# Order and PSUM accumulate flags of the per-step Q/K projections, their evacuation on ScalarE, and the engine that preloads the ALiBi bias for the transposed scores

A Trainium2 kernel in raw Bass, reviewed for correctness before it was run.

## The reference

~~~python
import numpy as np
import jax
import jax.numpy as jnp
def _softmax(x, axis=-1):
    return jax.nn.softmax(x, axis=axis)
def _gelu(x):
    return jax.nn.gelu(x, approximate=True)
def _silu(x):
    return jax.nn.silu(x)
def _sigmoid(x):
    return jax.nn.sigmoid(x)
def _layernorm(x, axis=-1, eps=1e-05):
    m = jnp.mean(x, axis=axis, keepdims=True)
    v = jnp.var(x, axis=axis, keepdims=True)
    return (x - m) / jnp.sqrt(v + eps)
def _scatter_add(tgt, idx, src, axis=0):
    return tgt.at[idx].add(src)
def _segment_sum(src, seg, n):
    return jax.ops.segment_sum(src, seg, n)
kernel_name = 'mk_xattn_ffn_d1_seqx_r8_4324cc'
def setup_inputs(seed: int=0):
    np.random.seed(seed)
    _w = jnp.asarray
    def _rec_inputs():
        import jax
        import jax.numpy as jnp
        _rk = jax.random.key(seed)
        x = -0.0002928 + 1 * jax.random.normal(jax.random.fold_in(_rk, 1), (16, 128, 128), jnp.float32)
        _lenS = 128 - jax.random.randint(jax.random.fold_in(_rk, 7), (16,), 0, max(1, 128 // 4) + 1, jnp.int32)
        _lenS2 = 128 - jax.random.randint(jax.random.fold_in(_rk, 8), (16,), 0, max(1, 128 // 4) + 1, jnp.int32)
        _ctx_1024P = jax.random.normal(jax.random.fold_in(_rk, 11), (16, 16, 128), jnp.float32)
        _ctx_1024c = jax.random.dirichlet(jax.random.fold_in(_rk, 511), 0.3 * jnp.ones((16,), jnp.float32), (16, 128))
        _ctx_1024t = jnp.einsum('bsk,bkd->bsd', _ctx_1024c, _ctx_1024P)
        _ctx_1024t = _ctx_1024t * jax.lax.rsqrt(jnp.mean(jnp.square(_ctx_1024t)) + 1e-12) * 0.953939
        ctx_1024 = -1.39393e-06 + 0.999914 * (_ctx_1024t + 0.3 * jax.random.normal(jax.random.fold_in(_rk, 611), (16, 128, 128), jnp.float32))
        return (x, ctx_1024)
    x, ctx_1024 = _rec_inputs()
    def _L0_xattn_setup():
        import jax, jax.numpy as jnp
        import numpy as np
        import math
        H = 16
        D = 128
        DH = D // H
        A = 1000.0
        def _alibi_bias(L, dtype):
            hh = jnp.arange(1, H + 1, dtype=jnp.float32)
            m = jnp.exp(-jnp.power(5000.0, (hh - 1.0) / (H - 1.0) * 0.8))
            seq = jnp.arange(L, dtype=jnp.float32)
            dist = jnp.abs(seq[:, None] - seq[None, :])
            bias = m[:, None, None] * jax.nn.softplus(A + dist)
            return bias.astype(dtype)
        key = jax.random.key(seed)
        ks = jax.random.split(key, 11)
        B, L = (2, 256)
        s = 1.0 / math.sqrt(D)
        inp = {'q': jax.random.normal(ks[0], (B, L, D), jnp.float32), 'k': jax.random.normal(ks[1], (B, L, D), jnp.float32), 'v': jax.random.normal(ks[2], (B, L, D), jnp.float32), 'Wq': jax.random.normal(ks[3], (D, D), jnp.float32) * s, 'bq': jnp.zeros((D,), jnp.float32), 'Wk': jax.random.normal(ks[4], (D, D), jnp.float32) * s, 'bk': jnp.zeros((D,), jnp.float32), 'Wv': jax.random.normal(ks[5], (D, D), jnp.float32) * s, 'bv': jnp.zeros((D,), jnp.float32), 'Wo': jax.random.normal(ks[6], (D, D), jnp.float32) * s, 'bo': jnp.zeros((D,), jnp.float32)}
        return inp
    _L0_xattn_all = _L0_xattn_setup()
    _L0_xattn_in = {k: v for k, v in _L0_xattn_all.items() if k in ('Wq', 'bq', 'Wk', 'bk', 'Wv', 'bv', 'Wo', 'bo')}
    del _L0_xattn_all
    def _L0_ffn_setup():
        import jax, jax.numpy as jnp
        import numpy as np
        B, S, D = (2, 256, 128)
        E, K, F = (16, 2, 64)
        FS = 128
        key = jax.random.key(seed)
        ks = jax.random.split(key, 8)
        def w(k, shape, fan_in):
            return jax.random.normal(k, shape, jnp.float32) / np.sqrt(fan_in).astype(np.float32)
        return {'x': jax.random.normal(ks[0], (B, S, D), jnp.float32), 'Wr': w(ks[1], (D, E), D), 'Wg': w(ks[2], (E, D, F), D), 'Wu': w(ks[3], (E, D, F), D), 'Wd': w(ks[4], (E, F, D), F), 'Sg': w(ks[5], (D, FS), D), 'Su': w(ks[6], (D, FS), D), 'Sd': w(ks[7], (FS, D), FS)}
    _L0_ffn_all = _L0_ffn_setup()
    _L0_ffn_in = {k: v for k, v in _L0_ffn_all.items() if k in ('Wr', 'Wg', 'Wu', 'Wd', 'Sg', 'Su', 'Sd')}
    del _L0_ffn_all
    return {'x': x, 'ctx_1024': ctx_1024, 'L0_xattn_Wq': _L0_xattn_in['Wq'], 'L0_xattn_bq': _L0_xattn_in['bq'], 'L0_xattn_Wk': _L0_xattn_in['Wk'], 'L0_xattn_bk': _L0_xattn_in['bk'], 'L0_xattn_Wv': _L0_xattn_in['Wv'], 'L0_xattn_bv': _L0_xattn_in['bv'], 'L0_xattn_Wo': _L0_xattn_in['Wo'], 'L0_xattn_bo': _L0_xattn_in['bo'], 'L0_ffn_Wr': _L0_ffn_in['Wr'], 'L0_ffn_Wg': _L0_ffn_in['Wg'], 'L0_ffn_Wu': _L0_ffn_in['Wu'], 'L0_ffn_Wd': _L0_ffn_in['Wd'], 'L0_ffn_Sg': _L0_ffn_in['Sg'], 'L0_ffn_Su': _L0_ffn_in['Su'], 'L0_ffn_Sd': _L0_ffn_in['Sd']}
def reference(x, ctx_1024, L0_xattn_Wq, L0_xattn_bq, L0_xattn_Wk, L0_xattn_bk, L0_xattn_Wv, L0_xattn_bv, L0_xattn_Wo, L0_xattn_bo, L0_ffn_Wr, L0_ffn_Wg, L0_ffn_Wu, L0_ffn_Wd, L0_ffn_Sg, L0_ffn_Su, L0_ffn_Sd):
    import jax
    import jax.numpy as jnp
    def _L0_xattn_ref(q, k, v, Wq, bq, Wk, bk, Wv, bv, Wo, bo):
        import jax, jax.numpy as jnp
        import numpy as np
        import math
        H = 16
        D = 128
        DH = D // H
        A = 1000.0
        def _alibi_bias(L, dtype):
            hh = jnp.arange(1, H + 1, dtype=jnp.float32)
            m = jnp.exp(-jnp.power(5000.0, (hh - 1.0) / (H - 1.0) * 0.8))
            seq = jnp.arange(L, dtype=jnp.float32)
            dist = jnp.abs(seq[:, None] - seq[None, :])
            bias = m[:, None, None] * jax.nn.softplus(A + dist)
            return bias.astype(dtype)
        B, L, _ = q.shape
        def proj(x, W, b):
            return (x @ W.T + b).reshape(B, L, H, DH).transpose(0, 2, 1, 3)
        Q = proj(q, Wq, bq)
        K = proj(k, Wk, bk)
        V = proj(v, Wv, bv)
        scores = jnp.einsum('bhid,bhjd->bhij', Q, K) / math.sqrt(DH)
        scores = scores + _alibi_bias(L, scores.dtype)[None]
        attn = jax.nn.softmax(scores, axis=-1)
        x = jnp.einsum('bhij,bhjd->bhid', attn, V)
        x = x.transpose(0, 2, 1, 3).reshape(B, L, D)
        return x @ Wo.T + bo
    def _L0_ffn_ref(x, Wr, Wg, Wu, Wd, Sg, Su, Sd):
        import jax, jax.numpy as jnp
        import numpy as np
        B, S, D = (2, 256, 128)
        E, K, F = (16, 2, 64)
        FS = 128
        b, s, d = x.shape
        T = b * s
        xf = x.reshape(T, d)
        shared = jax.nn.silu(xf @ Sg) * (xf @ Su) @ Sd
        probs = jax.nn.softmax(xf @ Wr, axis=-1)
        topk_p, topk_i = jax.lax.top_k(probs, K)
        n_exp = Wr.shape[1]
        cw = jnp.zeros((T, n_exp), x.dtype).at[jnp.arange(T)[:, None], topk_i].add(topk_p)
        def step(acc, ew):
            wg, wu, wd, c = ew
            y = jax.nn.silu(xf @ wg) * (xf @ wu) @ wd
            return (acc + y * c[:, None], None)
        routed, _ = jax.lax.scan(step, jnp.zeros_like(xf), (Wg, Wu, Wd, cw.T))
        return (routed + shared).reshape(b, s, d)
    x = x + _L0_xattn_ref(_layernorm(x, axis=-1), ctx_1024, ctx_1024, L0_xattn_Wq, L0_xattn_bq, L0_xattn_Wk, L0_xattn_bk, L0_xattn_Wv, L0_xattn_bv, L0_xattn_Wo, L0_xattn_bo)
    x = x + _L0_ffn_ref(_layernorm(x, axis=-1), L0_ffn_Wr, L0_ffn_Wg, L0_ffn_Wu, L0_ffn_Wd, L0_ffn_Sg, L0_ffn_Su, L0_ffn_Sd)
    return x
_drawn_inputs = setup_inputs
def setup_inputs(seed=0):
    import zlib
    import numpy as np
    out = dict(_drawn_inputs(seed))
    spreads = {'L0_xattn_bq': (0.0, 0.1),
     'L0_xattn_bk': (0.0, 0.1),
     'L0_xattn_bv': (0.0, 0.1),
     'L0_xattn_bo': (0.0, 0.1)}
    factors = {}
    for name, (base, spread) in spreads.items():
        noise = np.random.default_rng([zlib.crc32(name.encode()), seed]).standard_normal(out[name].shape)
        drawn = base * np.exp(spread * noise) if base else spread * noise
        out[name] = jnp.asarray(drawn.astype(out[name].dtype))
    for name, factor in factors.items():
        out[name] = (out[name] * factor).astype(out[name].dtype)
    return out
~~~

## The kernel before

This version failed with a data race:

~~~text
PsumBankConflict: PSUM bank conflict (core 0): Activation READ(ps_st1) and the earlier PE WRITE(ps_st1) both use PSUM bank 3, partitions 0-31, and nothing orders them: the earlier instruction is PE instruction #206 and engine Activation is only synchronized with PE instructions through #205. Two engines may not access one 2048-byte PSUM bank within the same 32-partition quadrant at the same time, reads included and whether or not their bytes overlap (here partitions 0-127 on PE and 0-127 on Activation): the bank is one single-ported RAM per partition and the hardware does not arbitrate. On trn2 the NEFF runs to completion and NRT reports TRAINIUM_NC_ERROR_TYPE_PSUM_COLLISION (NRT_EXEC_COMPLETED_WITH_ERR, code 1004), a colliding read can return corrupted data and a colliding Activation or DVE write is mostly dropped; measured for every pairing of a PE write, an Activation read or write and a DVE read or write in one block, clean across quadrants and across banks. Order the two with a semaphore wait, or put them on different banks. (neuron-cc's scheduler fences such pairs, in a pass concourse does not run; Tile serializes the accesses to each PSUM bank.)
Prior Instruction I-610 :  PE Matmult wait:S[xT_sb]>=3 out=[dt.float32@ps_st1_set:[[512, 128], [1, 256]]] in=[dt.float32@xnT_set:[[256, 128], [1, 256]], dt.float32@wT_set:[[512, 128], [1, 128]]] start_tensor_calc=False stop_tensor_calc=True tile_size=(128, 128) tile_position=(0, 0)  update:S[q_mm]++1
[cut]
~~~

Parts that the change does not touch are left out, as marked.

~~~python
from contextlib import ExitStack
import numpy as np
import concourse.bass as bass
from concourse import mybir
F32 = mybir.dt.float32
F32R = mybir.dt.float32r
F16 = mybir.dt.float16
BF16 = mybir.dt.bfloat16
ALU = mybir.AluOpType
ACT = mybir.ActivationFunctionType
AX_X = mybir.AxisListType.X
P = 128
H, DH = 16, 8
HG = 4
NHG = H // HG
NB = 2
T = NB * P
E, FE = 16, 64
NCH = E * FE // P + 1
SHARED = NCH - 1
PAIRS = SHARED // 2
EPS = 1e-5
BIAS_A = 1000.0
BIAS_SCALE = 16384.0
SPLIT_SLOPES = 7
SMALL_SLOPES = 4
SROWS = 4 * DH
ZROWS = 96
AROWS = ZROWS + 2
ER = 32 + E
# ... lines 31 to 42 left out
def xattn_moe_kernel(nc, x, ctxT, wqkvoT, bqk, bv, bo, wgT, wuT, wd, wr, c_ident, c_dist, c_select, out):
    NG = x.shape[1] // NB
# ... lines 45 to 50 left out
    with stack:
        def sb(name, shape, dt=F32):
            return stack.enter_context(nc.sbuf_tensor(name, shape, dt))
        def psum(name, shape):
            return stack.enter_context(nc.psum_tensor(name, shape, F32))
        def sem(name):
            return stack.enter_context(nc.semaphore(name))
        x_all = sb("x_all", [P, NG * NB, P])
        x1_all = sb("x1_all", [P, NG * NB, P])
        wT = sb("wT", [P, 4, P])
        bqk_sb = sb("bqk_sb", [P, 2])
        bv_rep, bo_rep = sb("bv_rep", [P, P]), sb("bo_rep", [P, P])
# ... lines 63 to 72 left out
        slope_small = sb("slope_small", [P, SMALL_SLOPES, P], BF16)
        bias_T = sb("bias_T", [P, 2, HG * P])
        neg_half, eps_sb = sb("neg_half", [P, NB]), sb("eps_sb", [P, NB])
        ctx_all = sb("ctx_all", [P, NG * T])
        ctx_g = sb("ctx_g", [P, T])
        stats1, mv1 = sb("stats1", [P, NB, 6]), sb("mv1", [P, NB, 2])
        ve1, rstd1 = sb("ve1", [P, NB]), sb("rstd1", [P, NB])
        xn, xnT = sb("xn", [P, NB, P]), sb("xnT", [P, T])
        qk_parts = sb("qk_parts", [P, 2, 2, T], F16)
        stacks_sb = sb("stacks_sb", [AROWS, 2, 2, H, T], F16)
# ... lines 83 to 111 left out
        qk_dram = nc.dram_tensor("qk_dram", [2, 5, P, T], F16, kind="Internal").ap()
        cw_dram = nc.dram_tensor("cw_dram", [NG, E, T], F32, kind="Internal").ap()
        ps_s = [psum("ps_s0", [P, 512]), psum("ps_s1", [P, 512])]
        ps_st = [psum("ps_st0", [P, 512]), psum("ps_st1", [P, 512])]
        ps_pv = psum("ps_pv", [P, 512])
        def scores_bank(a, g):
            return ps_st[g % 2 if at_start(a) else (g + 1) % 2]
        ps_up = [psum("ps_up0", [P, 2, T]), psum("ps_up1", [P, 2, T])]
        ps_m = psum("ps_m", [P, 512])
        ps_nm = ps_pv[0:2 * H, T:T + P // 2].bitcast(F16)
        ps_qk, ps_v, ps_k0 = ps_st[1], ps_s[1][:, 0:T], ps_s[0][:, 0:T]
        ps_x2T, ps_lg, ps_cwT = ps_st[0][:, 0:T], ps_st[0][:, T:T + NB * E], ps_pv[0:E, 0:T]
        ps_xT = ps_st[0][:, T:2 * T]
        ps_bias = (ps_up[0][:].rearrange("p k t -> p (k t)"), ps_m[:])
        ps_dn, ps_aT, ps_o = ps_m[:, 0:T], ps_m[:, T:T + P], ps_m[:, T + P:2 * T]
        ps_spread = [bank[:, i * T:(i + 1) * T] for bank in (ps_s[0], ps_s[1], ps_st[1], ps_st[0]) for i in range(2)]
        s_x, s_wqkvo, s_small, s_ident, s_dist, s_wg, s_wu, s_wd, s_x_rest, s_ctx_rest = (
            sem(n) for n in ("s_x", "s_wqkvo", "s_small", "s_ident", "s_dist", "s_wg", "s_wu", "s_wd", "s_x_rest",
# ... lines 130 to 133 left out
        wd_half, dve_setup, act_setup = sem("wd_half"), sem("dve_setup"), sem("act_setup")
        xT_mm, q_mm, k_mm, v_mm, s_mm, nm_mm, st_mm, pv_mm, pvT_mm, aT_mm, o_mm, x2T_mm, lg_mm, cwT_mm, up_mm, dn_mm = (
            sem(n) for n in ("xT_mm", "q_mm", "k_mm", "v_mm", "s_mm", "nm_mm", "st_mm", "pv_mm", "pvT_mm", "aT_mm", "o_mm",
                             "x2T_mm", "lg_mm", "cwT_mm", "up_mm", "dn_mm"))
        xT_sb, qkhi_sb, nm_sb, exp_sb, pvev_sb, aT_sb, x2hi_sb, lexp_sb, cwT_sb, tanh_sb = (
            sem(n) for n in ("xT_sb", "qkhi_sb", "nm_sb", "exp_sb", "pvev_sb", "aT_sb", "x2hi_sb", "lexp_sb", "cwT_sb",
                             "tanh_sb"))
        st1_sb, mv1_sb, xn_sb, qklo_sb, v_sb, max_sb, nh_sb, ns_sb, rden_sb, attn_sb, x1_sb, st2_sb, mv2_sb, x2n_sb = (
# ... lines 142 to 150 left out
        bias_mm, bias_sb = sem("bias_mm"), sem("bias_sb")
        seed0_sb, seed1_sb, seeds_sb = sem("seed0_sb"), sem("seed1_sb"), sem("seeds_sb")
        nmr2_sb, minus_sb, hv_sb = sem("nmr2_sb"), sem("minus_sb"), sem("hv_sb")
        zero_sb, dve_pads, act_pads, pool_pads = (
            sem(n) for n in ("zero_sb", "dve_pads", "act_pads", "pool_pads"))
        ROUTE = 6
# ... lines 157 to 165 left out
        def _(sp):
            def write_parts(p, buf):
                if not (at_start(p) or (isinstance(p, int) and p == 1)):
                    sp.wait_ge(st_mm, 2 * NHG * (p - 1))
                sp.wait_ge(qkhi_sb, 2 * p + 1)
                sp.wait_ge(qklo_sb, 2 * p + 1)
# ... lines 172 to 235 left out
            sp.dma_start(ident[:], c_ident).then_inc(s_ident, 16)
            sp.dma_start(wT[:], wqkvoT).then_inc(s_wqkvo, 16)
            sp.dma_start(bqk_sb[:], bqk).then_inc(s_wqkvo, 16)
            sp.dma_start(ctx_all[:, 0:2 * T], ctxT[:, 0:2 * T]).then_inc(s_ctx, 16)
            sp.dma_start(dist16[:], c_dist).then_inc(s_dist, 16)
            sp.dma_start(bv_rep[:], bass.AP(bv.tensor, 0, [[0, P], [1, P]])).then_inc(s_small, 16)
            sp.dma_start(bo_rep[:], bass.AP(bo.tensor, 0, [[0, P], [1, P]])).then_inc(s_small, 16)
            write_parts(0, 0)
            stack_k(0, 0)
            stack_q(0, 0)
            sp.wait_ge(s_stack, 64)
            sp.dma_start(x_all[:, 2 * NB:4 * NB, :], x[:, 2 * NB:4 * NB, :]).then_inc(s_x, 16)
            step(None, 0, 1, 2, 0)
            load_rest()
            run_steps(sp, step)
            store(NG - 2)
            store(NG - 1)
            sp.wait_ge(s_out, 16 * NG)
        @block.tensor
        def _(pe):
            mm = nc.tensor.matmul
            def keep_clock(n, bank=None):
                for _ in range(n):
                    nc.tensor.transpose(ps_up[1][:, 0, 0:P] if bank is None else bank, ident[:], ident[:])
            def project_x(p):
                pe.wait_ge(xn_sb, p + 1)
                for b in range(NB):
                    last = nc.tensor.transpose(ps_xT[:, b * P:(b + 1) * P], xn[:, b, :], ident[:])
                last.then_inc(xT_mm, 1)
            def project_q(p):
                pe.wait_ge(xT_sb, p + 1)
                if at_start(p):
                    pe.wait_ge(dve_setup, 2)
                    pe.wait_ge(s_wqkvo, 32)
                mm(ps_qk[:, 0:T], wT[:, 0, :], xnT[:], start=at_start(p), stop=True, skip_group_check=True).then_inc(q_mm, 1)
            def project_k(p):
                if at_start(p):
                    pe.wait_ge(s_ctx, 16)
                    pe.wait_ge(s_wqkvo, 32)
                elif isinstance(p, int) and p == 2:
                    pe.wait_ge(s_ctx, 32)
                mm(ps_k0 if at_start(p) else ps_qk[:, T:2 * T], wT[:, 1, :], ctx_all[:, bass.ds(p * T, T)],
                   start=True, stop=True, skip_group_check=True).then_inc(k_mm, 1)
            def project_v(p):
                pe.wait_ge(ctx_sb, p + 1)
                if not at_start(p):
                    pe.wait_ge(max_sb, 2 * NHG * p)
                if isinstance(p, int) and p == 2:
                    pe.wait_ge(s_ctx_rest, 16)
                for b in range(NB):
                    last = mm(ps_v[:, b * P:(b + 1) * P], ctx_g[:, b * P:(b + 1) * P], wT[:, 2, :], start=True, stop=True)
                last.then_inc(v_mm, 1)
            def scores(a, b, g, buf):
                bank, n = ps_s[g % 2], 2 * NHG * a + NHG * b + g
                if b == 0 and g == 0:
                    pe.wait_ge(s_stack, 64 * a + 64)
                    if at_start(a):
                        pe.wait_ge(s_dist, 16)
                        pe.wait_ge(act_setup, 1)
                        pe.wait_ge(own, 6)
                        pe.wait_ge(dve_pads, 1)
                        pe.wait_ge(act_pads, 1)
                    elif isinstance(a, int) and a == 1:
                        pe.wait_ge(act_pads, 3)
                elif b == 0 and g == 1:
                    pe.wait_ge(v_sb, a + 1)
                elif g > 0 or at_start(a):
                    pe.wait_ge(max_sb, n - 1)
                if g == 0 and not at_start(a):
                    pe.wait_ge(seeds_sb, 2 * a - 1 + b)
                elif g == 0:
                    mm(bank[:], dist16[:], slope_hi[:, 0:HG, :], start=True, stop=False, skip_group_check=True)
                for h in range(HG * g, HG * g + HG):
                    o = (h - HG * g) * P
                    last = mm(bank[:, o:o + P], qs[buf][0:ZROWS, h, b * P:(b + 1) * P],
                              ks[buf][0:ZROWS, h, b * P:(b + 1) * P],
                              start=(g > 0), stop=True, skip_group_check=True)
                last.then_inc(s_mm, 1)
            def shift_T(a, b):
# ... lines 315 to 318 left out
            def bias(bank, g):
                h0, first, last = HG * g, True, None
                n_split = min(max(SPLIT_SLOPES - h0, 0), HG)
                n_small = min(max(SPLIT_SLOPES + SMALL_SLOPES - h0, 0), HG) - n_split
                if n_split:
                    for part in (slope_hi, slope_lo):
                        last = mm(bank[:, 0:n_split * P], dist16[:], part[:, h0:h0 + n_split, :], start=first, stop=False,
                                  skip_group_check=True)
                        first = False
                if n_small:
                    j = h0 + n_split - SPLIT_SLOPES
                    last = mm(bank[:, n_split * P:(n_split + n_small) * P], dist16[:], slope_small[:, j:j + n_small, :],
                              start=first, stop=False, skip_group_check=True)
                    first = False
                return first, last
# ... lines 334 to 339 left out
            def scores_T(a, b, g, buf, f=None):
                bank, n = scores_bank(a, g), 2 * NHG * a + NHG * b + g
                seeded = not at_start(a) and (b, g) in ((0, 0), (1, 0), (1, 1))
                if f is not None:
# ... lines 344 to 348 left out
                elif seeded:
                    pe.wait_ge(seed1_sb, 2 * a + g - 1)
                elif not (at_start(a) and b == 0 and g < 2):
                    pe.wait_ge(exp_sb, n - 1)
                if g == 0:
                    pe.wait_ge(s_nm[b], 16 * a + 16)
# ... lines 355 to 358 left out
                for h in range(HG * g, HG * g + HG):
                    o = (h - HG * g) * P
                    last = mm(bank[:, o:o + P], ks[buf][:, h, b * P:(b + 1) * P], qs[buf][:, h, b * P:(b + 1) * P],
                              start=first, stop=True, skip_group_check=True)
                    first = False
                last.then_inc(st_mm, 1)
            def weigh_values(a, b, f=None):
                pe.wait_ge(exp_sb, 2 * NHG * a + NHG * (b + 1))
                if b == 0:
                    pe.wait_ge(v_sb, a + 1)
# ... lines 369 to 373 left out
                for r in range(2):
                    n = (3, 1)[r]
                    for c in range(4):
                        h = 4 * c + 3 * r
                        last = mm(ps_pv[32 * c:32 * c + 32, r * 3 * P:(r * 3 + n) * P], v_aug[:, b, r, c, :],
                                  probs[:, b, h * P:(h + n) * P], start=True, stop=True, skip_group_check=True)
                last.then_inc(pv_mm, 1)
            def values_T(a, b):
# ... lines 382 to 394 left out
            def project_out(a, b):
                pe.wait_ge(aT_sb, 2 * a + b + 1)
                mm(ps_o, attnT[:], wT[:, 3, :], start=True, stop=True).then_inc(o_mm, 1)
            def expert_in_T(f):
                pe.wait_ge(x2n_sb, NB * f + NB)
# ... lines 400 to 402 left out
            def router(f):
                for b in range(NB):
                    for n, (u, w) in enumerate(((x2_lo, wr_hi), (x2_hi, wr_lo), (x2_hi, wr_hi))):
                        last = mm(ps_lg[:, b * E:(b + 1) * E], u[:, b * P:(b + 1) * P], w[:], start=(n == 0), stop=(n == 2))
                last.then_inc(lg_mm, 1)
            def weights_T(f, a):
# ... lines 409 to 414 left out
            def weights_T_twice(f):
                pe.wait_ge(cw_sb, f + 1)
                for row in (0, 32):
                    for b in range(NB):
                        last = mm(ps_pv[row:row + E, b * P:(b + 1) * P], cw[:, b, :], ident[:], start=True, stop=True,
                                  skip_group_check=True)
                last.then_inc(cwT_mm, 1)
            def up(f, c):
# ... lines 423 to 430 left out
                for k, weights in enumerate(gate_up):
                    for n, w in enumerate(weights):
                        mm(ps_up[c % 2][:, k, :], w[:, c, :], x2_hi[:], start=(k == 0 and n == 0), stop=False,
                           skip_group_check=True)
                if c == 0:
                    pe.wait_ge(x2lo_sb, f + 1)
                for k, (hi, _) in enumerate(gate_up):
                    last = mm(ps_up[c % 2][:, k, :], hi[:, c, :], x2_lo[:], start=False, stop=True, skip_group_check=True)
                last.then_inc(up_mm, 1)
            def down(f, chunks, buf, out_product=None, weighted_sb=None, by_dve=0):
                for c in chunks:
# ... lines 442 to 456 left out
                    for b in range(NB):
                        last = mm(ps_dn[:, b * P:(b + 1) * P], hid[:, buf, c, b * P:(b + 1) * P], wd_sb[:, c, :],
                                  start=(c == 0 and b == 0), stop=(c == SHARED), skip_group_check=True)
                    last.then_inc(dn_mm, 1)
            def first():
                scores(0, 0, 0, 0)
                scores(0, 0, 1, 0)
                keep_clock(1)
                project_q(1)
                project_k(1)
                scores(0, 0, 2, 0)
# ... lines 468 to 475 left out
                scores(0, 1, 2, 0)
                keep_clock(3)
                scores(0, 1, 3, 0)
                keep_clock(9)
                scores_T(0, 0, 0, 0)
                shift_T(0, 1)
                scores_T(0, 0, 1, 0)
                scores_T(0, 0, 2, 0)
                scores_T(0, 0, 3, 0)
                scores_T(0, 1, 0, 0)
                weigh_values(0, 0)
                scores_T(0, 1, 1, 0)
                values_T(0, 0)
                scores_T(0, 1, 2, 0)
                scores_T(0, 1, 3, 0)
                attention_T(0, 0, None)
                weigh_values(0, 1)
                project_out(0, 0)
                project_v(1)
                values_T(0, 1)
                attention_T(0, 1, None)
                project_x(2)
            def step(f, a, p, q, abuf):
                def late_down(*chunks):
                    if not at_start(f): down(f - 1, chunks, abuf, f)
                scores(a, 0, 0, abuf)
                project_out(f, 1)
                scores(a, 0, 1, abuf)
                if p is not None:
                    project_k(p)
                    project_q(p)
                late_down(0, 1, 2, 3)
                scores(a, 0, 2, abuf)
                scores(a, 0, 3, abuf)
                expert_in_T(f)
                late_down(4, 5)
                up(f, 0)
                up(f, 1)
                scores(a, 1, 0, abuf)
                scores(a, 1, 1, abuf)
                shift_T(a, 0)
                router(f)
                up(f, 2)
                scores(a, 1, 2, abuf)
                scores(a, 1, 3, abuf)
                up(f, 3)
                late_down(6)
                scores_T(a, 0, 0, abuf)
                scores_T(a, 0, 1, abuf, f=f)
                late_down(7)
                shift_T(a, 1)
                second_half(f, a, p, q, abuf)
            def second_half(f, a, p, q, abuf):
                up(f, 4)
                scores_T(a, 0, 2, abuf)
                weights_T(f, a)
                scores_T(a, 0, 3, abuf)
                up(f, 5)
                if not at_start(f): down(f - 1, (8,), abuf)
                scores_T(a, 1, 0, abuf)
# ... lines 536 to 554 left out
            keep_clock(3)
            project_q(0)
            keep_clock(5)
            project_v(0)
# ... lines 559 to 566 left out
            def spread(*chunks):
                for c in chunks:
                    last = mm(ps_spread[c], select_r[:, c, :], cwT_r[:], start=True, stop=True, skip_group_check=True)
                last.then_inc(spread_mm, 1)
            project_out(f, 1)
            keep_clock(6, ps_st[1][:, 0:P])
            down(f - 1, range(4), 1 - last, f)
            down(f - 1, (4, 5), 1 - last, by_dve=2)
            expert_in_T(f)
            keep_clock(5, ps_st[1][:, 0:P])
            up(f, 0)
            router(f)
# ... lines 579 to 599 left out
        def _(act):
            fn = nc.scalar.activation
            def x_T(p):
                act.wait_ge(xT_mm, p + 1)
                fn(xnT[:], ps_xT, ACT.Copy).then_inc(xT_sb, 1)
            def qk_first():
                act.wait_ge(s_wqkvo, 32)
                act.wait_ge(k_mm, 1)
                fn(qk_parts[:, 1, 0, :], ps_k0, ACT.Identity, bias=bqk_sb[:, 1:2]).then_inc(qkhi_sb, 1)
                x_T(0)
                act.wait_ge(dve_setup, 2)
                act.wait_ge(q_mm, 1)
                fn(qk_parts[:, 0, 0, :], ps_qk[:, 0:T], ACT.Identity, bias=bqk_sb[:, 0:1]).then_inc(qkhi_sb, 1)
            def qk_high(p, k):
                if k:
                    act.wait_ge(k_mm, p + 1)
                    act.wait_ge(s_kd, 32 * p)
                else:
                    act.wait_ge(q_mm, p + 1)
                    act.wait_ge(s_qd, 16 * p)
                fn(qk_parts[:, k, 0, :], ps_qk[:, k * T:(k + 1) * T], ACT.Identity, bias=bqk_sb[:, k:k + 1]).then_inc(qkhi_sb, 1)
            def shift_copy(a, b):
                act.wait_ge(nm_mm, 2 * a + b + 1)
                if not at_start(a):
                    act.wait_ge(s_nm[b], 16 * a)
                fn(nmT[:, b, :], ps_nm, ACT.Copy).then_inc(nm_sb, 1)
            def exponential(a, b, g):
                act.wait_ge(st_mm, 2 * NHG * a + NHG * b + g + 1)
                if g == 0 and not at_start(a):
                    act.wait_ge(pv_mm, 2 * a + b - 1)
                fn(probs[:, b, g * HG * P:(g + 1) * HG * P], scores_bank(a, g)[:], ACT.Exp).then_inc(exp_sb, 1)
            def seed_first(a, p):
                if p is not None:
                    act.wait_ge(qklo_sb, 2 * p + 2)
                if isinstance(a, int) and a == 1:
                    act.wait_ge(bias_sb, 2)
                fn(ps_st[1][:], bias_T[:, 0, :], ACT.Copy).then_inc(seed0_sb, 1)
            def seed_second(a, g):
                act.wait_ge(exp_sb, 2 * NHG * a + NHG + g - 1)
                fn(ps_st[(g + 1) % 2][:], bias_T[:, g, :], ACT.Copy).then_inc(seed1_sb, 1)
            def seed_scores(a, b):
                act.wait_ge(max_sb, 2 * NHG * a + (NHG - 1 if b else -1))
                if isinstance(a, int) and a == 1 and b == 0:
                    act.wait_ge(bias_sb, 2)
                fn(ps_s[0][:], bias_T[:, 0, :], ACT.Copy).then_inc(seeds_sb, 1)
            def values_copy(a, b):
                act.wait_ge(pv_mm, 2 * a + b + 1)
                if not (at_start(a) and b == 0):
                    act.wait_ge(pvT_mm, 2 * a + b)
                fn(pv_sb[:], ps_pv[:], ACT.Copy).then_inc(pvev_sb, 1)
            def attention_copy(a, b):
                act.wait_ge(aT_mm, 2 * a + b + 1)
                if not (at_start(a) and b == 0):
                    act.wait_ge(o_mm, 2 * a + b)
                fn(attnT[:], ps_aT, ACT.Copy).then_inc(aT_sb, 1)
            def norm2(a, b):
                act.wait_ge(nmr2_sb, 2 * a + b + 1)
                act.wait_ge(x1_sb, 2 * a + b + 1)
                if not at_start(a):
                    act.wait_ge(x2T_mm, a)
                fn(x2n[:, b, :], x1_all[:, a * NB + b, :], ACT.Identity, bias=nmr2[:, b:b + 1],
                   scale=rstd2[:, b:b + 1]).then_inc(x2n_sb, 1)
            def x2_high(f):
                act.wait_ge(x2T_mm, f + 1)
                if not at_start(f):
                    act.wait_ge(up_mm, NCH * f)
                fn(x2_hi[:], ps_x2T, ACT.Copy).then_inc(x2hi_sb, 1)
            def router_exp(f):
                act.wait_ge(lsh_sb, f + 1)
                if not at_start(f):
                    act.wait_ge(route_sb, ROUTE * f)
                fn(le[:], lsh[:], ACT.Exp).then_inc(lexp_sb, 1)
            def weights_copy(f):
                act.wait_ge(cwT_mm, f + 1)
                if not at_start(f):
                    act.wait_ge(s_cwd, 16 * f)
                fn(cwT[:], ps_cwT, ACT.Copy).then_inc(cwT_sb, 1)
            def tanh(f, c):
                act.wait_ge(up_mm, NCH * f + c + 1)
                if not (at_start(f) and c < 2):
                    act.wait_ge(tg_sb, NCH * f + max(c - 1, 0))
                fn(th[:, c % 2, :], ps_up[c % 2][:, 0, :], ACT.Tanh, scale=0.5).then_inc(tanh_sb, 1)
            def up_weights_high():
                act.wait_ge(s_wu, 16)
                fn(wu_hi[:], wu_sb[:], ACT.Copy).then_inc(act_setup, 1)
            def first():
                qk_high(1, 1)
                qk_high(1, 0)
                shift_copy(0, 0)
                up_weights_high()
                shift_copy(0, 1)
                for b in range(NB):
                    for g in range(NHG):
                        exponential(0, b, g)
                        if (b, g) == (1, 0): values_copy(0, 0)
                attention_copy(0, 0)
                values_copy(0, 1)
                seed_scores(1, 0)
                attention_copy(0, 1)
                x_T(2)
                act.wait_ge(s_wd, 16)
                fn(wd_sb[:], wd_sb[:], ACT.Copy, scale=0.5).then_inc(wd_half, 1)
            def step(f, a, p, q, abuf):
                if p is not None: qk_high(p, 1)
                norm2(f, 0)
                if p is not None: qk_high(p, 0)
                norm2(f, 1)
                x2_high(f)
                seed_scores(a, 1)
                tanh(f, 0)
                tanh(f, 1)
                shift_copy(a, 0)
                tanh(f, 2)
                seed_first(a, p)
                router_exp(f)
                tanh(f, 3)
                exponential(a, 0, 0)
                shift_copy(a, 1)
                second_half(f, a, p, q)
            def second_half(f, a, p, q):
                exponential(a, 0, 1)
                tanh(f, 4)
                exponential(a, 0, 2)
                weights_copy(f)
                seed_second(a, 0)
                exponential(a, 0, 3)
                tanh(f, 5)
                seed_second(a, 1)
                exponential(a, 1, 0)
                values_copy(a, 0)
                exponential(a, 1, 1)
                exponential(a, 1, 2)
                exponential(a, 1, 3)
                tanh(f, 6)
                attention_copy(a, 0)
                tanh(f, 7)
                values_copy(a, 1)
                if p is not None: seed_scores(p, 0)
                attention_copy(a, 1)
                if q is not None: x_T(q)
                tanh(f, 8)
            def fill(tile, column):
                words = tile.bitcast(F32)
                fn(words, bass.AP(column, 0, [[1, words.shape[0]]] + [[0, n] for n in words.shape[1:]]), ACT.Copy).then_inc(act_pads, 1)
            nc.scalar.preload_act_table(ACT.Exp)
            act.wait_ge(zero_sb, 2)
            fill(stacks_sb[:, 0, 1], zero)
            act.wait_ge(act_pads, 1)
            act.wait_ge(dve_pads, 1)
            fill(ks[0][ZROWS:AROWS], ones16)
            act.wait_ge(s_ctx, 16)
            act.dma_start(wg_sb[:], wgT).then_inc(s_wg, 16)
            act.dma_start(wr_sb[:], wr).then_inc(s_wg, 16)
            qk_first()
            act.wait_ge(s_ident, 16)
            for h in range(SPLIT_SLOPES):
                last = fn(slope_hi[:, h, :], ident[:], ACT.Copy, scale=float(m_hi[h]))
            last.then_inc(act_setup, 1)
            x_T(1)
            for h in range(SPLIT_SLOPES):
                fn(slope_lo[:, h, :], ident[:], ACT.Copy, scale=float(m_lo[h]))
            for j in range(SMALL_SLOPES):
                last = fn(slope_small[:, j, :], ident[:], ACT.Copy, scale=float(m[SPLIT_SLOPES + j]))
            last.then_inc(act_setup, 1)
            act.wait_ge(s_wg, 32)
            fn(wg_hi[:], wg_sb[:], ACT.Copy).then_inc(act_setup, 1)
            fn(wr_hi[:], wr_sb[:], ACT.Copy).then_inc(act_setup, 1)
            act.wait_ge(s_stack, 64)
            act.dma_start(wu_sb[:], wuT).then_inc(s_wu, 16)
# ... lines 769 to 773 left out
            act.wait_ge(s_select, 32)
            fn(select_r[:], select[:], ACT.Copy).then_inc(select_sb, 1)
            norm2(f, 0)
            norm2(f, 1)
            x2_high(f)
            tanh(f, 0)
# ... lines 780 to 785 left out
            act.wait_ge(pool_pads, 2)
            fn(cwT_hi[32:ER], ps_pv[32:ER, 0:T], ACT.Copy).then_inc(cwT_sb, 1)
            fn(cwT_r[0:E], ps_cwT, ACT.Copy).then_inc(cwT_sb, 1)
            for c in range(5, NCH):
                tanh(f, c)
        @block.vector
        def _(dve):
# ... lines 793 to 820 left out
            def qk_low(p, k):
                if at_start(p):
                    dve.wait_ge(qkhi_sb, 2 - k)
                else:
# ... lines 825 to 827 left out
                    else:
                        dve.wait_ge(s_qd, 16 * p)
                bank = ps_k0 if k and at_start(p) else ps_qk[:, k * T:(k + 1) * T]
                v.scalar_tensor_tensor(out=qk_parts[:, k, 1, :], in0=bank, scalar=bqk_sb[:, k:k + 1],
                                       in1=qk_parts[:, k, 0, :], op0=ALU.add, op1=ALU.subtract).then_inc(qklo_sb, 1)
            def values(p):
                dve.wait_ge(v_mm, p + 1)
                if at_start(p):
                    dve.wait_ge(s_small, 32)
                else:
                    dve.wait_ge(pv_mm, 2 * p)
                src = ps_v.rearrange("p (b c w) -> p b c w", b=NB, c=4)
                for r, (d0, w) in enumerate(((0, 3 * DH), (3 * DH, DH))):
                    bias = bv_rep[:].rearrange("p (c w) -> p c w", c=4)[:, :, d0:d0 + w].unsqueeze(1).to_broadcast([P, NB, 4, w])
                    last = v.tensor_tensor(v_aug[:, :, r, :, d0:d0 + w], src[:, :, :, d0:d0 + w], bias, ALU.add)
                last.then_inc(v_sb, 1)
            def row_max(a, b, g):
                dve.wait_ge(s_mm, 2 * NHG * a + NHG * b + g + 1)
                v.tensor_reduce(nmax[:, b, HG * g:HG * g + HG], ps_s[g % 2][:].rearrange("p (h j) -> p h j", h=HG), AX_X, ALU.max,
                                negate=True).then_inc(max_sb, 1)
            def max_high(a, b):
                dve.wait_ge(max_sb, 2 * NHG * a + NHG * (b + 1))
                v.tensor_copy(nsplit[:, b, 0, :], nmax[:, b, :]).then_inc(nh_sb, 1)
            def max_low(a, b):
                dve.wait_ge(nh_sb, 2 * a + b + 1)
                v.tensor_tensor(nsplit[:, b, 1, :], nmax[:, b, :], nsplit[:, b, 0, :], ALU.subtract).then_inc(ns_sb, 1)
            def bias_copy(g):
                dve.wait_ge(bias_mm, g + 1)
                v.tensor_copy(bias_T[:, g, :], ps_bias[g]).then_inc(bias_sb, 1)
            def row_sums(a, b):
                dve.wait_ge(pvT_mm, 2 * a + b + 1)
                row = ps_pv[:].ap[0]
                v.reciprocal(rden[:], bass.AP(ps_pv, 4 * DH - 1, [list(row), [P - 3, 4], [32, 4]])).then_inc(rden_sb, 1)
            def normalise(a, b):
                row = ps_pv[:].ap[0]
                dve.wait_ge(rden_sb, 2 * a + b + 1)
                if not (at_start(a) and b == 0):
                    dve.wait_ge(aT_mm, 2 * a + b)
                v.tensor_tensor(attn[:].rearrange("p (c l d) -> p l c d", c=4, l=4),
                                bass.AP(ps_pv, 0, [list(row), [P + DH, 4], [32, 4], [1, DH]]),
                                rden[:].unsqueeze(3).to_broadcast([P, 4, 4, DH]), ALU.mult).then_inc(attn_sb, 1)
            def residual1(a, b):
                dve.wait_ge(o_mm, 2 * a + b + 1)
                dve.wait_ge(xb_sb, a + 1)
                v.tensor_tensor(x1_all[:, a * NB + b, :], ps_o, xb[:, b, :], ALU.add).then_inc(x1_sb, 1)
            def norm2_stats(a, b):
                dve.wait_ge(x1_sb, 2 * a + b + 1)
                carry_wait()
                v.bn_stats(stats2[:, b, :], x1_all[:, a * NB + b, :]).then_inc(st2_sb, 1)
            def norm2_mean(a, b):
                dve.wait_ge(st2_sb, 2 * a + b + 1)
                if not at_start(a):
                    dve.wait_ge(nmr2_sb, 2 * a + b - 1)
                carry_wait()
                v.bn_aggr(mv2[:, b, :], stats2[:, b, :]).then_inc(mv2_sb, 1)
            def x2_low(f):
                dve.wait_ge(x2hi_sb, f + 1)
                if not at_start(f):
                    dve.wait_ge(up_mm, NCH * f)
# ... lines 887 to 940 left out
            def first():
                for g in range(NHG):
                    row_max(0, 0, g)
                max_high(0, 0)
                max_low(0, 0)
                for g in range(NHG):
                    row_max(0, 1, g)
                max_high(0, 1)
# ... lines 949 to 979 left out
                max_low(a, 0)
                gate(f, 0)
                hidden(f, 0, 1 - abuf)
                row_max(a, 1, 0)
                gate(f, 1)
                row_max(a, 1, 1)
                hidden(f, 1, 1 - abuf)
                router_max(f)
                router_shift(f)
                gate(f, 2)
                hidden(f, 2, 1 - abuf)
                row_max(a, 1, 2)
                route(f, 0)
                row_max(a, 1, 3)
                max_high(a, 1)
                route(f, 1)
                max_low(a, 1)
                route(f, 2)
                second_half(f, a, p, q, abuf)
            def second_half(f, a, p, q, abuf):
                gate(f, 3)
                route(f, 3)
                hidden(f, 3, 1 - abuf)
                route(f, 4)
                route(f, 5)
                route(f, 6)
                gate(f, 4)
                if q is not None: norm1_stats(q)
                hidden(f, 4, 1 - abuf)
                if q is not None: norm1_mean(q)
                gate(f, 5)
                hidden(f, 5, 1 - abuf)
                if not at_start(f): residual2(f - 1)
                if q is not None: norm1(q)
                row_sums(a, 0)
                normalise(a, 0)
                gate(f, 6)
                hidden(f, 6, 1 - abuf)
                gate(f, 7)
                residual1(a, 0)
                hidden(f, 7, 1 - abuf)
                norm2_stats(a, 0)
                row_sums(a, 1)
                norm2_mean(a, 0)
                normalise(a, 1)
                if p is not None: values(p)
                residual1(a, 1)
                norm2_stats(a, 1)
                norm2_mean(a, 1)
            v.memset(zero[:], 0.0).then_inc(zero_sb, 1)
            v.memset(ones16[:], two_ones).then_inc(zero_sb, 1)
            v.memset(stacks_sb[:, 0, 0].bitcast(F32), 0.0).then_inc(dve_pads, 1)
            norm1_stats(0)
            norm1_mean(0)
            dve.wait_ge(s_wqkvo, 32)
            v.tensor_scalar(wT[:, 0, :], wT[:, 0, :], q_scale, None, ALU.mult).then_inc(dve_setup, 1)
            v.tensor_scalar(bqk_sb[:, 0:1], bqk_sb[:, 0:1], q_scale, None, ALU.mult).then_inc(dve_setup, 1)
            norm1(0)
            qk_low(0, 1)
            norm1_stats(1)
# ... lines 1040 to 1186 left out
def kernel(x, ctx_1024, L0_xattn_Wq, L0_xattn_bq, L0_xattn_Wk, L0_xattn_bk, L0_xattn_Wv, L0_xattn_bv, L0_xattn_Wo,
# ... lines 1188 to 1196 left out
    B = x.shape[0]
# ... lines 1198 to 1214 left out
    aps = {n: nc.dram_tensor(f"in_{n}", a.shape, mybir.dt.from_np(a.dtype), kind="ExternalInput").ap()
           for n, a in arrays.items()}
    out = nc.dram_tensor("out_y", (P, B, P), F32, kind="ExternalOutput").ap()
# ... lines 1218 to 1221 left out
~~~

## The change

The Q and K projections of the next group share the bank `ps_qk = ps_st[1]`. The change issues Q first with `start=True` and K second with `start=False`, so that the `k_mm` count ScalarE waits on covers both writes to that bank. ScalarE runs `norm2(f, 0)` first, so the extra matmul does not leave it idle. The two bias preloads for the second batch row's transposed scores move from ScalarE (`seed_second`) to VectorE (`seed`), between the FFN chunks, which relieves ScalarE in the second half of a step.

~~~diff
--- before.py
+++ after.py
@@ -266,17 +266,17 @@
                 pe.wait_ge(xT_sb, p + 1)
                 if at_start(p):
                     pe.wait_ge(dve_setup, 2)
                     pe.wait_ge(s_wqkvo, 32)
-                mm(ps_qk[:, 0:T], wT[:, 0, :], xnT[:], start=at_start(p), stop=True, skip_group_check=True).then_inc(q_mm, 1)
+                mm(ps_qk[:, 0:T], wT[:, 0, :], xnT[:], start=True, stop=True, skip_group_check=True).then_inc(q_mm, 1)
             def project_k(p):
                 if at_start(p):
                     pe.wait_ge(s_ctx, 16)
                     pe.wait_ge(s_wqkvo, 32)
                 elif isinstance(p, int) and p == 2:
                     pe.wait_ge(s_ctx, 32)
                 mm(ps_k0 if at_start(p) else ps_qk[:, T:2 * T], wT[:, 1, :], ctx_all[:, bass.ds(p * T, T)],
-                   start=True, stop=True, skip_group_check=True).then_inc(k_mm, 1)
+                   start=at_start(p), stop=True, skip_group_check=True).then_inc(k_mm, 1)
             def project_v(p):
                 pe.wait_ge(ctx_sb, p + 1)
                 if not at_start(p):
                     pe.wait_ge(max_sb, 2 * NHG * p)
@@ -501,10 +501,10 @@
                 scores(a, 0, 0, abuf)
                 project_out(f, 1)
                 scores(a, 0, 1, abuf)
                 if p is not None:
+                    project_q(p)
                     project_k(p)
-                    project_q(p)
                 late_down(0, 1, 2, 3)
                 scores(a, 0, 2, abuf)
                 scores(a, 0, 3, abuf)
                 expert_in_T(f)
@@ -633,11 +633,8 @@
                     act.wait_ge(qklo_sb, 2 * p + 2)
                 if isinstance(a, int) and a == 1:
                     act.wait_ge(bias_sb, 2)
                 fn(ps_st[1][:], bias_T[:, 0, :], ACT.Copy).then_inc(seed0_sb, 1)
-            def seed_second(a, g):
-                act.wait_ge(exp_sb, 2 * NHG * a + NHG + g - 1)
-                fn(ps_st[(g + 1) % 2][:], bias_T[:, g, :], ACT.Copy).then_inc(seed1_sb, 1)
             def seed_scores(a, b):
                 act.wait_ge(max_sb, 2 * NHG * a + (NHG - 1 if b else -1))
                 if isinstance(a, int) and a == 1 and b == 0:
                     act.wait_ge(bias_sb, 2)
@@ -699,10 +696,10 @@
                 x_T(2)
                 act.wait_ge(s_wd, 16)
                 fn(wd_sb[:], wd_sb[:], ACT.Copy, scale=0.5).then_inc(wd_half, 1)
             def step(f, a, p, q, abuf):
+                norm2(f, 0)
                 if p is not None: qk_high(p, 1)
-                norm2(f, 0)
                 if p is not None: qk_high(p, 0)
                 norm2(f, 1)
                 x2_high(f)
                 seed_scores(a, 1)
@@ -720,12 +717,10 @@
                 exponential(a, 0, 1)
                 tanh(f, 4)
                 exponential(a, 0, 2)
                 weights_copy(f)
-                seed_second(a, 0)
                 exponential(a, 0, 3)
                 tanh(f, 5)
-                seed_second(a, 1)
                 exponential(a, 1, 0)
                 values_copy(a, 0)
                 exponential(a, 1, 1)
                 exponential(a, 1, 2)
@@ -853,8 +848,11 @@
                 v.tensor_tensor(nsplit[:, b, 1, :], nmax[:, b, :], nsplit[:, b, 0, :], ALU.subtract).then_inc(ns_sb, 1)
             def bias_copy(g):
                 dve.wait_ge(bias_mm, g + 1)
                 v.tensor_copy(bias_T[:, g, :], ps_bias[g]).then_inc(bias_sb, 1)
+            def seed(a, g):
+                dve.wait_ge(exp_sb, 2 * NHG * a + NHG + g - 1)
+                v.tensor_copy(ps_st[(g + 1) % 2][:], bias_T[:, g, :]).then_inc(seed1_sb, 1)
             def row_sums(a, b):
                 dve.wait_ge(pvT_mm, 2 * a + b + 1)
                 row = ps_pv[:].ap[0]
                 v.reciprocal(rden[:], bass.AP(ps_pv, 4 * DH - 1, [list(row), [P - 3, 4], [32, 4]])).then_inc(rden_sb, 1)
@@ -1005,9 +1003,11 @@
                 route(f, 6)
                 gate(f, 4)
                 if q is not None: norm1_stats(q)
                 hidden(f, 4, 1 - abuf)
+                seed(a, 0)
                 if q is not None: norm1_mean(q)
+                seed(a, 1)
                 gate(f, 5)
                 hidden(f, 5, 1 - abuf)
                 if not at_start(f): residual2(f - 1)
                 if q is not None: norm1(q)
~~~

## The check

The check is the build for the chip, then a run in the instruction-level simulator with its race detector on. The run must end, and the outputs must be finite and agree with the reference within bounds. The ways it can end:

A. it passes
B. a data race: two accesses to the same memory (SBUF, PSUM or DRAM) that nothing orders, a PSUM bank conflict among them
C. a semaphore race: a wait that different increments can meet, or an increment or clear that is not ordered with a wait and can change what the wait sees
D. deadlock or hang: instructions wait on each other for ever, whether the build finds the cycle, the simulator stops, or the run times out
E. NaN or inf turns up in an output or on the way
F. wrong values: finite, but they differ from the reference by more than the check allows
G. a read of memory that was never written or still holds another tile's data, or an access out of bounds
H. the build refuses the kernel: no space, an operand or instruction that the hardware rules do not allow, or a check of the builder such as low-precision accumulation
I. the chip stops the program with an error

## The review, before the run

**The reported conflict.** PE used to issue K (#205) and then Q (#206). Of PE's counts, ScalarE's `qk_high(p, 1)` waited only for `k_mm` and read the bank while Q was being written. Now `project_q(p)` precedes `project_k(p)`. PE completes in order, so `act.wait_ge(k_mm, p + 1)` covers both writes. `first()` already used this order. The next PE write to `ps_st[1]` is `scores_T(a, 0, 0)`, behind `seed_first`, which waits `qklo_sb >= 2p+2`. Closed.

**Q's write against earlier readers.** `project_q` waits `xT_sb >= p+1`. ScalarE issues `x_T(p)` after `exponential(…, 1, 3)` of the previous step, so every exp read of both `ps_st` banks is done. Closed.

**Written bits.** Q's `start=True` clears the whole bank and sets columns 0..255. K's `start=False` finds 256..511 clear, overwrites them and sets them. Nothing sits between the two matmuls in `first()` or `step`. For p=0, K goes to `ps_k0` with start true. Q(1) no longer accumulates onto Q(0). Afterwards all 512 bits are set, as the `seed_first` preload needs.

**VectorE seeds, banks.**
- For a≥1, `scores_bank(a, g)` is `ps_st[(g+1)%2]`, the same bank as in `seed`.
- `seed(a,0)` waits `exp_sb >= 8a+3`, which is exp(a,0,2), the last reader of `ps_st[1]`.
- `seed(a,1)` waits 8a+4, which is exp(a,0,3), the last reader of `ps_st[0]`.
- Each exp waited for its `st_mm`, so the PE writes are ordered transitively.
- VectorE's own earlier reads of these banks reach ScalarE or PE through `qklo_sb`, `x2lo_sb` and `lsh_sb` before those exps.

**VectorE seeds, bits.** scores_T(a,0,2) and (a,0,3) use one start per bank and leave all 512 bits set. VectorE writes do not touch the bits, so the seeded matmuls add to the preload. It is an fp32 copy of [128, 512] into PSUM, a legal dtype and exact.

**`bias_T` read on the engine that wrote it.** `seed` has no `bias_sb` wait of its own. However, `seed_scores(1, 0)` on ScalarE waits `bias_sb >= 2` before every exp of a=1, and `seed` waits on those exps. The order is transitive, and `bias_T` appears to be written only by `bias_copy`.

**Counts.** `seed1_sb` gets two increments per step, both from VectorE in order. PE waits `2a+g-1`: 1 and 2 at a=1, 3 and 4 at a=2. Only ScalarE increments `exp_sb`. The seeds are unconditional, so the last step (p and q None) has them too.

**Deadlock.**
- `seed(a,0)` needs exp(a,0,2), hence tanh(f,4) with gates up to 2, up(f,4) and scores_T(a,0,2).
- `seed(a,1)` needs weights_copy and exp(a,0,3), hence weights_T, fed by the route steps already passed on VectorE.
- Visible calls on PE ahead of scores_T(a,1,0), such as up(f,5) and down(f-1, 8), should need only VectorE work before the seeds.
- gate(f,5) follows the seeds, and tanh(f,5) needs only gate(f,3).
- No cycle found.

**ScalarE reorder.** `norm2(f, 0)` waits for `nmr2_sb`, `x1_sb` and `x2T_mm`, all fed by the previous step. The producer of `nmr2_sb` is not shown. The VectorE definitions run from `norm2_mean` straight to `x2_low`, so it is probably GpSimd. If it queued behind `qk_low(p, …)`, it would hang.

**ScalarE read against VectorE read of `ps_qk`.** The wait in `qk_low` for p≥1 is left out. The earlier run got through p=1 with two adjacent `qk_high` calls, so it must already be ordered.

**Least trust.** The step body after the Q matmul of p=2 was never reached by the failing run. Its `ps_m`, `ps_pv` and `ps_st[0]` hand-offs are partly in omitted lines (down, weights_T, the end of second_half). `project_x` waits only on `xn_sb`, so it must sit after `weigh_values(a, 1)`, as in `first()`.

Chances: A 71%, B 12%, C 2%, D 6%, E 1%, F 6%, G 1%, H 1%, I 0%.

Forecast: A.

## The result

The version produced NaN or inf.

~~~text
NonfiniteError: dt.float32@ps_st1_set:[[512, 128], [1, 512]]_acted has 34702 nonfinite elements, 52.9510498046875%
~~~

## The repair

A later version passed the same check. Against the failing version:

~~~diff
--- before.py
+++ after.py
@@ -303,19 +303,19 @@
                     pe.wait_ge(max_sb, n - 1)
                 if g == 0 and not at_start(a):
                     pe.wait_ge(seeds_sb, 2 * a - 1 + b)
                 elif g == 0:
                     mm(bank[:], dist16[:], slope_hi[:, 0:HG, :], start=True, stop=False, skip_group_check=True)
                 for h in range(HG * g, HG * g + HG):
                     o = (h - HG * g) * P
                     last = mm(bank[:, o:o + P], qs[buf][0:ZROWS, h, b * P:(b + 1) * P],
                               ks[buf][0:ZROWS, h, b * P:(b + 1) * P],
-                              start=(g > 0), stop=True, skip_group_check=True)
+                              start=(g > 0 and h == HG * g), stop=True, skip_group_check=True)
                 last.then_inc(s_mm, 1)
             def shift_T(a, b):
                 pe.wait_ge(ns_sb, 2 * a + b + 1)
                 if b == 1:
                     pe.wait_ge(nm_sb, 2 * a + 1)
                 nc.tensor.transpose(ps_nm, nsplit[:, b, :, :].rearrange("p s h -> p (s h)"), ident16[:]).then_inc(nm_mm, 1)
             def bias(bank, g):
                 h0, first, last = HG * g, True, None
                 n_split = min(max(SPLIT_SLOPES - h0, 0), HG)
~~~

## Why

**The fault.** It lies in a line that the change left alone, in `scores`: `start=(g > 0), stop=True, skip_group_check=True)`. For g of 1, 2 and 3, each of the four heads starts a new accumulation group in the same bank.

The Trainium skill's page "PSUM — Partial Sum Buffer" says that a starting matmul clears the written bits of its whole 2 KiB bank, in every quadrant it writes. It then sets the bits of its own columns only. After four such heads the data of all four remain, but only columns 384..511 have their bits set.

Groups 0 and 2 share `ps_s[0]` through `ps_s[g % 2]`, which `scores` assigns to `bank`. The order that does the harm is this:

1. `scores(0, 1, 2, 0)` is the last PE write to `ps_s[0]` in the code shown before a=1. It leaves columns 0..383 with clear bits.
2. `seed_scores(1, 0)` copies `bias_T[:, 0, :]` into `ps_s[0]`. A ScalarE write does not change the bits.
3. `scores(a, 0, 0, abuf)` with a=1 runs its heads with `start=False`. Heads 0 to 2 find clear bits and overwrite the bias. Only head 3 adds to it.
4. `row_max` therefore stores a maximum without bias for heads 0 to 2.
5. `scores_T(a, 0, 0, abuf)` goes to `ps_st[1]`. Q with `start=True` and K with `start=False` left all 512 bits set there, so the bias copied by `seed_first` is kept.
6. `exponential(a, 0, 0)` takes the exponential of score plus bias minus a maximum that lacks the bias.

At a=0 the fault is hidden. There group 0 begins with `mm(bank[:], dist16[:], slope_hi[:, 0:HG, :], start=True, ...)`, which sets every bit.

**The numbers.** The reference's bias is m·(1000 + dist).

| Head | m | Bias |
|---|---|---|
| 0 | 0.368 | 368 to 415 |
| 1 | 0.207 | 207 to 233 |
| 2 | 0.084 | 84 to 94 |
| 3 | 0.020 | about 20, and its maximum has it |

An fp32 exponential overflows above about 88.7. Heads 0 and 1 overflow everywhere, which is 2 × 16384 = 32768 elements. The message counts 34702. The remaining 1934 would be 12% of head 2, whose bias straddles the limit. The bank fits too: group 0 is in `ps_st[1]` only when a≥1.

**The repair.** The condition `start=(g > 0 and h == HG * g)` lets only the group's first head clear the bits. The other three heads find clear bits, overwrite and set them. All 512 bits are then set when the next seeded group 0 arrives, so its heads add to the bias. This restores the maximum itself and is a cure. It also changes groups 1 and 3 in `ps_s[1]`, where the result is the same because no seeded group uses that bank in the code shown. The repair has no other line.

**The change under review.** It did not create this fault: the `start=(g > 0)` line was there before. The earlier run stopped at the bank conflict with PE instruction #206. Its reorder and flag edits remain in the version that passed, so they were not at fault.

**Not settled.** The message names no trip. By code order `exponential(a, 0, 0)` with a=1 comes first. The host code that builds `c_dist` is left out, so the 1000 in the device's bias is inferred from `BIAS_A` and from the count.

## On a chip

It would do harm on a chip as well: the skill's PSUM page gives the same rule as measured on trn2, with wrong numbers and no error, so heads 0 to 2 would be shifted by a maximum without their bias. Whether ScalarE's `Exp` would return infinity there or a saturated value is shown by nothing above.

## The review in hindsight

The review had the right rule and applied it to one pair of banks only. It wrote "Afterwards all 512 bits are set, as the `seed_first` preload needs" and "scores_T(a,0,2) and (a,0,3) use one start per bank and leave all 512 bits set". Both concern `ps_st`. The other preload, `seed_scores` into `ps_s[0]`, was mentioned only for its `bias_sb` wait, and its bits were taken for granted.

Both lines needed were printed. `start=(g > 0)` stands inside the loop over heads, with no `first` flag as in `scores_T`. In `scores`, a≥1 drops the starting bias matmul and relies on the seed. Listing the starts in `ps_s[0]` from `scores(0, 1, 2, 0)` to the seeded group 0 shows columns 0..383 with clear bits.

The review rightly doubted the step body past the Q matmul of p=2, since the earlier run stopped at the read of that matmul's bank. Its list of doubtful places there, "Its `ps_m`, `ps_pv` and `ps_st[0]` hand-offs", omitted `ps_s[0]`, whose first seeded group is issued even before that matmul, and E got 1%. Its closing of the reported conflict and its reading of the Q and K flags hold up.

## What to carry to other kernels

Where a vector or scalar engine preloads a PSUM bank and matmuls without start are to add to it, find the last matmuls that wrote the bank and check that they left every column's written bit set. Several starts on disjoint columns of one bank, in the same quadrants, keep the data, but right after the last of them only its columns are set, so the harm can appear in a later user of the bank that relies on the bits. After a fix for a fault that ended the run early, trace every preload whose effect is used past that point, in unchanged lines too; here `seed_scores(1, 0)` itself came before the read at which the earlier run stopped.
